# A change to a kernel

A Trainium2 kernel in raw Bass. Each change is traced through the code before it is run; then its result is given, and at the end why.

## The inputs

From the reference program:

~~~python
kernel_name = 'mk_conv_preact_d1_conv_nchw384_r2_1af4f1'
_drawn_inputs = setup_inputs
def setup_inputs(seed: int=0):
    np.random.seed(seed)
    _w = jnp.asarray
    def _rec_inputs():
        import jax
        import jax.numpy as jnp
        _gk = jax.random.key(seed)
        x = -0.0003483 + 1 * jax.random.normal(jax.random.fold_in(_gk, 1), (16, 192, 48, 48), jnp.float32)
        return x
    x = _rec_inputs()
    def _L0_conv_setup():
        import jax, jax.numpy as jnp
        import numpy as np
        EPS = 1e-12
        key = jax.random.key(seed)
        k1, k2, k3 = jax.random.split(key, 3)
        b, c, H, W = (16, 192, 48, 48)
        heads = 8
        x = jax.random.normal(k1, (b, c, H, W), dtype=jnp.float32)
        w_qkv = jax.random.normal(k2, (c, 3 * c), dtype=jnp.float32) / np.sqrt(c)
        temperature = jnp.ones((1, heads, 1, 1), dtype=jnp.float32)
        w_out = jax.random.normal(k3, (c, c), dtype=jnp.float32) / np.sqrt(c)
        b_out = jnp.zeros((c,), dtype=jnp.float32)
        return {'x': x, 'w_qkv': w_qkv, 'temperature': temperature, 'w_out': w_out, 'b_out': b_out}
    _L0_conv_all = _L0_conv_setup()
    _L0_conv_in = {k: v for k, v in _L0_conv_all.items() if k in ('w_qkv', 'temperature', 'w_out', 'b_out')}
    del _L0_conv_all
    return {'x': x, 'L0_conv_w_qkv': _L0_conv_in['w_qkv'], 'L0_conv_temperature': _L0_conv_in['temperature'], 'L0_conv_w_out': _L0_conv_in['w_out'], 'L0_conv_b_out': _L0_conv_in['b_out']}
def setup_inputs(seed=0):
    import zlib
    import numpy as np
    out = dict(_drawn_inputs(seed))
    spreads = {'L0_conv_temperature': (1.0, 0.2), 'L0_conv_b_out': (0.0, 0.1)}
    factors = {}
    for name, (base, spread) in spreads.items():
        noise = np.random.default_rng([zlib.crc32(name.encode()), seed]).standard_normal(out[name].shape)
        drawn = base * np.exp(spread * noise) if base else spread * noise
        out[name] = jnp.asarray(drawn.astype(out[name].dtype))
    for name, factor in factors.items():
        out[name] = (out[name] * factor).astype(out[name].dtype)
    return out
~~~

## The kernel

This version passes the check below. Parts that the changes do not touch are left out, as marked.

~~~python
from contextlib import ExitStack
import numpy as np
import concourse.bass as bass
from concourse import mybir
ALU = mybir.AluOpType
ACT = mybir.ActivationFunctionType
F32 = mybir.dt.float32
F16 = mybir.dt.float16
BF16 = mybir.dt.bfloat16
AX_X = mybir.AxisListType.X
P = 128
HEADS = 8
CG = 6
GN_EPS = 1e-5
NORM_EPS = 1e-12
NX = 3
TOK_RING = 3
GN_COL = 400
X_SCALE = 1 / 8
M_SCALE = 8.0
W_SCALE = 16.0
A_SCALE = 16.0
NORM_FACTOR = W_SCALE * X_SCALE ** 2
LOGIT_FACTOR = NORM_FACTOR / (W_SCALE ** 2 * X_SCALE ** 2)
M_EVAC = M_SCALE / (W_SCALE ** 2 * A_SCALE)
G_C, G_HL, G_B = 192, 256, 448
def slot_is_vector(j):
    return j % 3 == 2
def preact_attention(nc, x, w_qkv, temperature, w_out, b_out, ident, groups, headmask, out):
    B, C, H, W = x.shape
    N = H * W
    D = C // HEADS
    C1 = C - P
    PAIRS = B // 2
    SLOTS = N // P
    HC = C // 2
    NH = HEADS // 2
    HALF = N // 2
    TILE = 3 * N
    BLOCKS = [(c, min(512, N - c)) for c in range(0, N, 512)]
    NB = len(BLOCKS)
    OUTS = [(t, c, w) for t in (0, 2, 1) for c, w in BLOCKS]
    NO = len(OUTS)
    NV = sum(slot_is_vector(j) for j in range(SLOTS))
    NA = SLOTS - NV
    CHUNKS = [(t, hf) for hf in (0, 1) for t in (0, 2, 1)]
    NC_ = len(CHUNKS)
    assert C == 192 and N % P == 0 and (2 * NO) % 2 == 0 and SLOTS % 6 == 0 and PAIRS % 2 == 0
    x_d = x.rearrange("b c h w -> b c (h w)")
    o_d = out.rearrange("b c h w -> b c (h w)")
    with ExitStack() as ctx:
        def sb(name, shape, dt=F32):
            return ctx.enter_context(nc.sbuf_tensor(name, shape, dt))
        def sem(name):
            return ctx.enter_context(nc.semaphore(name))
        x_sb = sb("x_sb", [P, NX * TILE])
        h_sb = sb("h_sb", [P, 2, 3, N], F16)
        l_sb = sb("l_sb", [P, 2, 3, N], F16)
        xn = sb("xn", [P, 2, HALF])
        tok = sb("tok", [P, TOK_RING, 2, 384], F16)
        w0 = sb("w0", [P, 3 * C])
        w1 = sb("w1", [P, 3 * C])
# ... lines 63 to 79 left out
        bias = sb("bias", [P, 3])
# ... lines 81 to 96 left out
        pf = sb("pf", [P, 3, 2 * C])
        ph = sb("ph", [P, 3, 2 * C], F16)
        pl = sb("pl", [P, 3, 2 * C], F16)
# ... lines 100 to 121 left out
        g_ps = ctx.enter_context(nc.psum_tensor("g_ps", [P, 2, 512], F32))
        s_ps = ctx.enter_context(nc.psum_tensor("s_ps", [P, 2, 512], F32))
        t_ps = ctx.enter_context(nc.psum_tensor("t_ps", [P, 2, 1024], F16))
        o_ps = ctx.enter_context(nc.psum_tensor("o_ps", [P, 2, 512], F32))
# ... lines 126 to 131 left out
        stored = [sem(f"stored{t}") for t in range(3)]
# ... lines 133 to 138 left out
        h_ok = sem("h_ok")
        xn_ok = sem("xn_ok")
        l_ok = sem("l_ok")
# ... lines 142 to 155 left out
        ph_ok = sem("ph_ok")
        pl_ok = sem("pl_ok")
# ... lines 158 to 177 left out
        out_mm = sem("out_mm")
        out_ok = sem("out_ok")
        STAT, GVAR, NORM, SOFT, ATTN = 6, 4, 2, 5, 5
        def need(eng, s, value):
            if not isinstance(value, int) or value > 0:
                eng.wait_ge(s, value)
        class Chain:
            def __init__(self, eng, s, base, length):
                self.eng, self.s, self.base, self.length, self.n = eng, s, base, length, 0
            def then(self, ins):
                ins.then_inc(self.s, 1)
                self.n += 1
                assert self.n <= self.length
                if self.n < self.length:
                    self.eng.wait_ge(self.s, self.base + self.n)
        def xcol(q, t, c, n):
            return x_sb[:, bass.ds((q % NX) * TILE + t * N + c, n)]
        def for_pairs(eng, step):
            step(-1)
            with eng.Fori(0, PAIRS // 2 - 1, 1) as i:
                for off in (0, 1):
                    step(2 * i + off, off, i)
            step(PAIRS - 2)
            step(PAIRS - 1)
        block = ctx.enter_context(nc.Block())
        @block.sync
        def _(sp):
            def fixed(v):
                return v if isinstance(v, int) else sp.snap(v)
            def ends(q):
                at, image = [fixed((q % NX) * TILE + t * N) for t in range(3)], [fixed(2 * q + b) for b in (0, 1)]
                def tile(dram, t):
                    rows = [(slice(0, P), slice(0, P), t // 2)] if t != 1 else \
                        [(slice(C1 * b, C1 * b + C1), slice(P, C), b) for b in (0, 1)]
                    return [(x_sb[part, bass.ds(at[t], N)],
                             dram[bass.ds(image[b], 1), chan, :].rearrange("o c n -> (o c) n")) for part, chan, b in rows]
                return tile
            def load(tile, par, t):
                for chip, dram in tile(x_d, t):
                    sp.dma_start(chip, dram).then_inc(x_in[t][par], 16)
            def store(tile, t):
                for chip, dram in tile(o_d, t):
                    sp.dma_start(dram, chip).then_inc(stored[t], 16)
            def step(p, par, more):
                out_tile, done = ends(p), {t: fixed(p * NO + (k + 1) * NB) for k, t in enumerate((0, 2, 1))}
                in_tile, landed = ends(p + NX), {t: fixed((p + 1) * (32 if t == 1 else 16)) for t in range(3)}
                for t_out, t_in in ((0, None), (2, 0), (1, 2), (None, 1)):
                    if t_out is not None:
                        sp.wait_ge(out_ok, done[t_out])
                        store(out_tile, t_out)
                    if t_in is not None and more:
                        sp.wait_ge(stored[t_in], landed[t_in])
                        load(in_tile, 1 - par, t_in)
            for q in range(NX):
                if q == 2:
                    sp.wait_ge(bn_done, 3)
                for t in (0, 2, 1):
                    load(ends(q), q % 2, t)
            with sp.Fori(0, (PAIRS - NX) // 2, 1) as i:
                for off in (0, 1):
                    step(2 * i + off, off, True)
            for p in range((PAIRS - NX) // 2 * 2, PAIRS):
                step(p, p % 2, p + NX < PAIRS)
            for t in range(3):
                sp.wait_ge(stored[t], PAIRS * (32 if t == 1 else 16))
        @block.gpsimd
        def _(pool):
            def split(q, par, cs):
                for c in cs:
                    t, hf = CHUNKS[c]
                    pool.wait_ge(h_ok, q * NC_ + c + 1)
                    pool.wait_ge(xn_ok, q * NC_ + c + 1)
                    if c == 0:
                        need(pool, out_mm, (q - 1) * NO)
                    nc.gpsimd.tensor_tensor(l_sb[:, par, t, hf * HALF:hf * HALF + HALF], xn[:, c % 2, :],
                                            h_sb[:, par, t, hf * HALF:hf * HALF + HALF], ALU.subtract).then_inc(l_ok, 1)
            def group_power(q):
                pool.wait_ge(var_ok, q + 1)
                nc.gpsimd.tensor_tensor(grs[:, :], gvar[:, :], minus_half[:, :].to_broadcast([P, 3]), ALU.pow
                                        ).then_inc(grs_ok, 1)
            def norm_power(q):
                pool.wait_ge(n8_ok, q + 1)
                nc.gpsimd.tensor_tensor(r8[:, :], n8[:, :], minus_half[0:HC, :].to_broadcast([HC, 8]), ALU.pow
                                        ).then_inc(r8_ok, 1)
            def low_products(q):
                for k in range(3):
                    pool.wait_ge(ph_ok, 3 * q + k + 1)
                    nc.gpsimd.tensor_tensor(pl[:, k, :], pf[:, k, :], ph[:, k, :], ALU.subtract).then_inc(pl_ok, 1)
            def step(p, par=None, half=None):
                first = isinstance(p, int) and p < 0
                par = p % 2 if isinstance(p, int) else par
                if first:
                    group_power(0)
                    split(0, 0, range(NC_))
                more, norm_next = (not isinstance(p, int) or p + k < PAIRS for k in (1, 2))
                if norm_next:
                    group_power(p + 2)
                if more:
                    low_products(p + 1)
                if norm_next:
                    split(p + 2, par, range(2))
                if more:
                    norm_power(p + 1)
                if norm_next:
                    split(p + 2, par, range(2, NC_))
            pool.wait_ge(fills, 1)
            for_pairs(pool, step)
        @block.scalar
        def _(act):
            act.dma_start(st_grp, groups).then_inc(c_in, 16)
            act.dma_start(st_id, ident).then_inc(c_in, 16)
            act.dma_start(w0[:, :], w_qkv[0:P, :]).then_inc(c_in, 16)
            act.dma_start(w1[0:C1, :], w_qkv[P:C, :]).then_inc(c_in, 16)
            act.dma_start(w1[C1:P, :], w_qkv[P:C, :]).then_inc(c_in, 16)
            act.dma_start(mask[:, :], headmask).then_inc(c_in, 16)
            act.dma_start(st_wo, w_out.rearrange("(j p) c -> p j c", j=2)).then_inc(c_in, 16)
            with nc.allow_non_contiguous_dma(reason="biases and temperatures, once"):
                act.dma_start(bias[:, 0:1], b_out[0:P].rearrange("(p o) -> p o", o=1)).then_inc(c_in, 16)
                act.dma_start(bias[0:C1, 1:2], b_out[P:C].rearrange("(p o) -> p o", o=1)).then_inc(c_in, 16)
                act.dma_start(bias[C1:P, 1:2], b_out[P:C].rearrange("(p o) -> p o", o=1)).then_inc(c_in, 16)
                t_d = temperature.rearrange("a (j g) b c -> (a b c g) j", j=2)
                for g in range(NH):
                    act.dma_start(tmp2[g * D:g * D + D, :], t_d[g:g + 1, :].to_broadcast([D, 2])).then_inc(c_in, 16)
            def split(q, par, cs):
                for c in cs:
                    t, hf = CHUNKS[c]
                    if c == 0:
                        act.wait_ge(norm, (q + 1) * NORM)
                        need(act, out_mm, (q - 1) * NO)
                        if isinstance(q, int) and q == 0:
                            act.wait_ge(set_v, 2)
                    need(act, l_ok, q * NC_ + c - 1)
                    src = xcol(q, t, hf * HALF, HALF)
                    nc.scalar.activation(xn[:, c % 2, :], src, ACT.Identity,
                                         bias=rb[:, 1, t:t + 1], scale=rb[:, 0, t:t + 1]).then_inc(xn_ok, 1)
                    nc.scalar.activation(h_sb[:, par, t, hf * HALF:hf * HALF + HALF], src, ACT.Identity,
                                         bias=rb[:, 1, t:t + 1], scale=rb[:, 0, t:t + 1]).then_inc(h_ok, 1)
            def to_tok(q, j):
                act.wait_ge(tr_mm, q * SLOTS + j + 1)
                need(act, gram_mm, q * SLOTS + j + 1 - TOK_RING)
                nc.scalar.copy(tok[:, j % TOK_RING, :, :].rearrange("p b n -> p (b n)"), t_ps[:, j % 2, 0:768]
                               ).then_inc(tok_a, 1)
            def spread_norms(q):
                act.wait_ge(rq_mm, q + 1)
                nc.scalar.copy(rq[:, :, :].rearrange("p a c -> p (a c)"), s_ps[0:HC, 0, 0:4 * HC]).then_inc(rq_ok, 1)
            def exp(q):
                act.wait_ge(soft, (q + 1) * SOFT)
                nc.scalar.activation(ez[:, :, :], lz[:, :, :], ACT.Exp).then_inc(exp_ok, 1)
            def high_v(q):
                for b in (0, 1):
                    act.wait_ge(v_mm, 2 * q + b + 1)
                    nc.scalar.copy(vh[:, b, :], s_ps[0:HC, b, 0:2 * C]).then_inc(vh_ok, 1)
            def high_m(q):
                act.wait_ge(fills, 1)
                act.wait_ge(m_mm, 2 * q + 1)
                nc.scalar.mul(mh0[:, :, :].rearrange("p b c -> p (b c)"), s_ps[:, 0, 0:2 * C], M_EVAC).then_inc(mh_ok, 1)
                act.wait_ge(m_mm, 2 * q + 2)
                m1 = mh1[:, :, :].rearrange("p t c -> p (t c)")
                nc.scalar.mul(m1[0:C1, 0:C], s_ps[0:C1, 1, 0:C], M_EVAC)
                nc.scalar.mul(m1[C1:P, C:2 * C], s_ps[C1:P, 1, 0:C], M_EVAC).then_inc(mh_ok, 1)
            def small_gram(q):
                act.wait_ge(gram_mm, (q + 1) * SLOTS)
                for b in (0, 1):
                    nc.scalar.copy(e16[:, b, :], g_ps[:, b, G_C:512]).then_inc(e_ok, 1)
            def high_gram(q):
                for b in (0, 1):
                    act.wait_ge(gfull, 2 * q + b + 1)
                    nc.scalar.copy(q16[:, b, 0, :], g_ps[:, b, 0:256]).then_inc(gh_ok, 1)
            def high_t(q, k):
                src = g_ps[:, k, :] if k < 2 else s_ps[:, 0, :]
                act.wait_ge(t_mm, 3 * q + k + 1)
                nc.scalar.copy(tq[:, k, 0, :], src[:, 0:C]).then_inc(th_ok, 1)
            def high_p(q, k):
                act.wait_ge(pf_ok, 3 * q + k + 1)
                nc.scalar.copy(ph[:, k, :], pf[:, k, :]).then_inc(ph_ok, 1)
            LATE = 2
            def step(p, par=None, half=None):
                first = isinstance(p, int) and p < 0
                loop = not isinstance(p, int)
                par = p % 2 if not loop else par
                if first:
                    split(0, 0, range(NC_))
                gram, small = loop or p + 1 < PAIRS, not first
                late = {1: NC_ - 2, 4: NC_ - 1}
                for j in range(SLOTS):
                    if gram and not slot_is_vector(j):
                        to_tok(p + 1, j)
                    if gram and not first and j in late:
                        split(p + 1, 1 - par, [late[j]])
                    if small and j == 1:
                        spread_norms(p)
                    if small and j == 5:
                        exp(p)
                    if small and j == 10:
                        high_v(p)
                    if small and j == 13:
                        high_m(p)
                if gram:
                    small_gram(p + 1)
                    high_gram(p + 1)
                    high_t(p + 1, 0)
                    for k in (1, 2):
                        high_t(p + 1, k)
                        high_p(p + 1, k - 1)
                    high_p(p + 1, 2)
                if loop or p + 2 < PAIRS:
                    split(p + 2, par, range(NC_ - LATE))
            for_pairs(act, step)
        @block.vector
        def _(dve):
            V = nc.vector
# ... lines 389 to 416 left out
            dve.wait_ge(fills, 1)
            def low(dst, src, hi):
                return V.scalar_tensor_tensor(out=dst, in0=src, scalar=W_SCALE, in1=hi, op0=ALU.mult, op1=ALU.subtract)
            low(wl0[:, :], w0[:, qk], wh0[:, :])
# ... lines 421 to 427 left out
            wv_ps = s_ps[0:HC, 0, 0:2 * C].rearrange("p (j c) -> p j c", j=2)
            V.tensor_scalar(wvh[:, :, :], wv_ps, W_SCALE, None, ALU.mult).then_inc(set_v, 1)
            dve.wait_ge(set_v, 3)
            low(wvl[:, :, :], wv_ps, wvh[:, :, :]).then_inc(set_v, 1)
            def piece(q, par, half, k):
                t, (c, w) = (0, 2, 1)[k // NB], BLOCKS[k % NB]
                if k % NB == 0:
                    dve.wait_ge(x_in[t][par], (half + 1) * (32 if t == 1 else 16))
                ins = V.bn_stats(bnst[:, t, 6 * (k % NB):6 * (k % NB) + 6], xcol(q, t, c, w))
                if k % NB == NB - 1:
                    ins.then_inc(bn_done, 1)
            def channel_stats(q):
                dve.wait_ge(bn_done, 3 * q + 3)
                V.memset(msq[:, :], 0.0)
# ... lines 442 to 462 left out
            def scale_shift(q):
                dve.wait_ge(grs_ok, q + 1)
                need(dve, h_ok, q * NC_)
                ch = Chain(dve, norm, q * NORM, NORM)
                ch.then(V.tensor_scalar(rb[:, 0, :], grs[:, :], X_SCALE, None, ALU.mult))
                ch.then(V.scalar_tensor_tensor(out=rb[:, 1, :], in0=gsum[:, :, 0], scalar=-1.0, in1=rb[:, 0, :],
                                               op0=ALU.mult, op1=ALU.mult))
            def to_tok(q, j):
                dve.wait_ge(tr_mm, q * SLOTS + j + 1)
                need(dve, gram_mm, q * SLOTS + j + 1 - TOK_RING)
                V.tensor_copy(tok[:, j % TOK_RING, :, :].rearrange("p b n -> p (b n)"), t_ps[:, j % 2, 0:768]
                              ).then_inc(tok_v, 1)
            def norms(q):
                dve.wait_ge(nrm_mm, q + 1)
                V.tensor_scalar(n8[:, :], s_ps[0:HC, 0, 0:8], NORM_EPS ** 2 * NORM_FACTOR, None, ALU.max
                                ).then_inc(n8_ok, 1)
            def diagonals(q):
                dve.wait_ge(r8_ok, q + 1)
                V.tensor_tensor(dq[:, :, :], r8[:, 4:8].unsqueeze(2).to_broadcast([HC, 4, HC]),
                                id32[:, :].unsqueeze(1).to_broadcast([HC, 4, HC]), ALU.mult).then_inc(dq_ok, 1)
                V.tensor_tensor(rk[:, :], r8[:, 0:4], temp4[:, :], ALU.mult).then_inc(rk_ok, 1)
# ... lines 484 to 513 left out
            def low_v(q):
                for b in (0, 1):
                    dve.wait_ge(vh_ok, 2 * q + b + 1)
                    V.tensor_tensor(vl[:, b, :], s_ps[0:HC, b, 0:2 * C], vh[:, b, :], ALU.subtract).then_inc(vl_ok, 1)
            def low_m(q):
# ... lines 519 to 526 left out
                lowm(l1[C1:P, C:2 * C], s_ps[C1:P, 1, 0:C], h1[C1:P, C:2 * C]).then_inc(ml_ok, 1)
            def low_gram(q):
                for b in (0, 1):
                    dve.wait_ge(gh_ok, 2 * q + b + 1)
                    V.tensor_tensor(q16[:, b, 1, :], g_ps[:, b, 0:256], q16[:, b, 0, :], ALU.subtract
                                    ).then_inc(gl_ok, 1)
            def z_copy(q):
                dve.wait_ge(z_mm, q + 1)
                V.tensor_copy(z16[:, :, :].rearrange("p b c -> p (b c)"), z_ps).then_inc(z_ok, 1)
            def low_t(q, k):
                src = g_ps[:, k, :] if k < 2 else s_ps[:, 0, :]
                dve.wait_ge(th_ok, 3 * q + k + 1)
                w = (w0 if k < 2 else w1)[:, qk]
                V.tensor_tensor(pf[:, k, :], src[:, 0:2 * C], w, ALU.mult).then_inc(pf_ok, 1)
                V.tensor_tensor(tq[:, k, 1, :], src[:, 0:C], tq[:, k, 0, :], ALU.subtract).then_inc(tl_ok, 1)
            def result(q, par, n):
                t, c, w = OUTS[n]
                dve.wait_ge(out_mm, q * NO + n + 1)
                xs = xcol(q, t, c, w)
                V.scalar_tensor_tensor(out=xs, in0=o_ps[:, (par + n) % 2, 0:w], scalar=bias[:, t:t + 1], in1=xs,
                                       op0=ALU.add, op1=ALU.add).then_inc(out_ok, 1)
            def step(p, par=None, half=None):
                first = isinstance(p, int) and p < 0
                loop = not isinstance(p, int)
                if not loop:
                    par, half = p % 2, p // 2
                if first:
                    for k in range(3 * NB):
                        piece(0, 0, 0, k)
                    channel_stats(0)
                    group_variance(0)
                    scale_shift(0)
                gram, small, norm_next = loop or p + 1 < PAIRS, not first, loop or p + 2 < PAIRS
                pieces = list(range(3 * NB)) if norm_next else []
                if small:
                    diagonals(p)
                for j in range(SLOTS):
                    if gram and slot_is_vector(j):
                        to_tok(p + 1, j)
                    if small and j == 2:
                        softmax_in(p)
                    if small and j == 5:
                        softmax_out(p)
                    if small and j == 11:
                        low_v(p)
                    if small and j == 14:
                        low_m(p)
                    if j >= 6 and pieces:
                        piece(p + 2, par, half + 1, pieces.pop(0))
                for n in range(NO):
                    if small:
                        result(p, par, n)
                    if gram and n == 1:
                        low_gram(p + 1)
                    if pieces:
                        piece(p + 2, par, half + 1, pieces.pop(0))
                    if gram and n == 3:
                        z_copy(p + 1)
                    if norm_next and n == 4:
                        channel_stats(p + 2)
                    if norm_next and n == 6:
                        group_variance(p + 2)
                    if norm_next and n == 7:
                        scale_shift(p + 2)
                    if gram and n == 10:
                        norms(p + 1)
                    if gram and n in (5, 7, 8):
                        low_t(p + 1, {5: 0, 7: 1, 8: 2}[n])
            for_pairs(dve, step)
        @block.tensor
        def _(pe):
            def mm(dst, lhs, rhs, start, stop=False):
                return nc.tensor.matmul(dst, lhs, rhs, start=start, stop=stop, skip_group_check=True)
            pe.wait_ge(c_in, 16 * (10 + NH))
            for j in (0, 1):
                cols = slice(2 * C + HC * j, 2 * C + HC * j + HC)
                nc.tensor.transpose(s_ps[0:HC, 0, C * j:C * j + P], w0[:, cols], st_id)
                last = nc.tensor.transpose(s_ps[0:HC, 0, C * j + P:C * j + C], w1[0:C1, cols], st_id[0:C1, 0:C1])
            last.then_inc(wv_tr, 1)
            def group_sums(q):
                pe.wait_ge(stat, (q + 1) * STAT)
                for dst, srcs in ((0, ((0, 0), (1, 4))), (1, ((1, 1), (0, 2), (2, 3))), (2, ((2, 0), (1, 5)))):
                    for k, (src, g) in enumerate(srcs):
                        last = mm(s_ps[:, 1, GN_COL + 6 * dst:GN_COL + 6 * dst + 6], grp[:, g, :],
                                  parts[:, :, src, :], k == 0, k == len(srcs) - 1)
                last.then_inc(gn_mm, 1)
            def transposes(q, par, j):
                if j < 2:
                    need(pe, tok_v, q * NV)
                    need(pe, tok_a, q * NA)
                elif slot_is_vector(j - 2):
                    pe.wait_ge(tok_v, q * NV + (j - 2) // 3 + 1)
                else:
                    pe.wait_ge(tok_a, q * NA + (j - 2) - (j - 1) // 3 + 1)
                if j == 0:
                    pe.wait_ge(h_ok, q * NC_ + 3)
                    pe.wait_ge(l_ok, q * NC_ + 3)
                if j * P == HALF:
                    pe.wait_ge(h_ok, q * NC_ + 6)
                    pe.wait_ge(l_ok, q * NC_ + 6)
                bank = t_ps[:, j % 2, 0:768].rearrange("p (b n) -> p b n", b=2)
                px = slice(P * j, P * j + P)
                for b in (0, 1):
                    nc.tensor.transpose(bank[:, b, 0:P], h_sb[:, par, 2 * b, px], id16[:, :])
                    nc.tensor.transpose(bank[:, b, 256:384], l_sb[:, par, 2 * b, px], id16[:, :])
                nc.tensor.transpose(bank[:, :, P:P + C1], h_sb[:, par, 1, px], id16[:, :])
                nc.tensor.transpose(bank[:, :, P + C1:P + 2 * C1], l_sb[:, par, 1, px], id16[:, :]).then_inc(tr_mm, 1)
            def gram(q, j):
                if slot_is_vector(j):
                    pe.wait_ge(tok_v, q * NV + j // 3 + 1)
                else:
                    pe.wait_ge(tok_a, q * NA + j - (j + 1) // 3 + 1)
                if j == 0:
                    need(pe, tl_ok, 3 * q)
# ... lines 641 to 659 left out
            def gram_weights(q, ready):
                z = z16
                if not ready:
                    pe.wait_ge(gl_ok, 2 * q + 2)
                else:
                    pe.wait_ge(z_ok, q + 1)
                for b in (0, 1):
                    dst = g_ps[:, b, 0:2 * C]
                    hi, lo = (q16[:, b, i, 0:P] for i in (0, 1))
                    if not ready:
                        mm(dst, hi, wh0[:, :], True)
                        mm(dst, hi, wl0[:, :], False)
                        mm(dst, lo, wh0[:, :], False)
                    else:
                        mm(dst, z[:, b, 0:P], wh1[:, :], False)
                        mm(dst, z[:, b, 0:P], wl1[:, :], False, True).then_inc(t_mm, 1)
                if not ready:
                    need(pe, ml_ok, 2 * q)
                for k in (range(3, 5) if ready else range(3)):
                    for b in (0, 1):
                        dst = s_ps[C1 * b:C1 * b + C1, 0, 0:2 * C]
                        hi, lo = (q16[:, b, i, P:C] for i in (0, 1))
                        lhs, rhs = ((hi, wh0), (hi, wl0), (lo, wh0), (z[:, b, P:C], wh1), (z[:, b, P:C], wl1))[k]
                        last = mm(dst, lhs, rhs[:, :], k == 0, k == 4)
                if ready:
                    last.then_inc(t_mm, 1)
                    return
                for b in (0, 1):
                    for i in (0, 1):
                        rows = slice(C1 * i, C1 * i + C1)
                        nc.tensor.transpose(z_ps[rows, C * b:C * b + P], q16[:, b, i, P:C], id16[:, :])
                        last = nc.tensor.transpose(z_ps[rows, C * b + P:C * b + C], q16[0:C1, b, i, C:256],
                                                   id16[0:C1, 0:C1])
                last.then_inc(z_mm, 1)
# ... lines 694 to 715 left out
            def spread_norms(q):
                pe.wait_ge(dq_ok, q + 1)
                mm(s_ps[0:HC, 0, 0:4 * HC], mask[:, :], dq[:, :, :].rearrange("p a c -> p (a c)"), True, True
                   ).then_inc(rq_mm, 1)
# ... lines 720 to 729 left out
            def folded_weights(q):
                pe.wait_ge(vl_ok, 2 * q + 2)
                for b in (0, 1):
                    for j in (0, 1):
# ... lines 734 to 744 left out
                                      wo[:, j, P * b:P * b + C], j == 0 and k == 0, j == 1 and k == 2)
                last.then_inc(m_mm, 1)
            def result(q, par, n):
                t, c, w = OUTS[n]
                if n == 0:
                    pe.wait_ge(ml_ok, 2 * q + 2)
                if n >= 2:
                    pe.wait_ge(out_ok, q * NO + n - 1)
                dst = o_ps[:, (par + n) % 2, 0:w]
                h, l = (a[:, par, :, c:c + w] for a in (h_sb, l_sb))
                if t != 1:
                    b = t // 2
                    mm(dst, mh0[:, b, 0:P], h[:, t, :], True)
                    mm(dst, mh0[:, b, 0:P], l[:, t, :], False)
                    mm(dst, mh1[:, t, :], h[:, 1, :], False)
                    mm(dst, mh1[:, t, :], l[:, 1, :], False)
                    mm(dst, ml0[:, b, 0:P], h[:, t, :], False)
                    mm(dst, ml1[:, t, :], h[:, 1, :], False, True).then_inc(out_mm, 1)
                else:
                    mm(dst, mh1[:, 1, :], h[:, 1, :], True)
                    mm(dst, mh1[:, 1, :], l[:, 1, :], False)
                    mm(dst, ml1[:, 1, :], h[:, 1, :], False)
                    for k, (m, a) in enumerate(((mh0, h), (mh0, l), (ml0, h))):
                        for b in (0, 1):
                            last = mm(dst[C1 * b:C1 * b + C1, :], m[:, b, P:C], a[:, 2 * b, :], False, k == 2)
                    last.then_inc(out_mm, 1)
            def step(p, par=None, half=None):
                first = isinstance(p, int) and p < 0
                loop = not isinstance(p, int)
                par = p % 2 if not loop else par
                if first:
                    pe.wait_ge(set_v, 4)
                    pe.wait_ge(fills, 1)
                    group_sums(0)
                more, small, norm_next = loop or p + 1 < PAIRS, not first, loop or p + 2 < PAIRS
                if more:
                    transposes(p + 1, 1 - par, 0)
                    transposes(p + 1, 1 - par, 1)
                for j in range(SLOTS):
                    if more:
                        gram(p + 1, j)
                        if j + 2 < SLOTS:
                            transposes(p + 1, 1 - par, j + 2)
                    if small and j == 0:
                        spread_norms(p)
                    if small and j == 8:
                        attn_values(p)
                    if small and j == 11:
                        folded_weights(p)
                for n in range(NO):
                    if small:
                        result(p, par, n)
                    if more and n == 0:
                        finish_gram(p + 1)
                    if more and n == 2:
                        gram_weights(p + 1, False)
                    if more and n == 4:
                        gram_weights(p + 1, True)
                    if norm_next and n == 5:
                        group_sums(p + 2)
                    if more and n == 9:
                        norms_and_scores(p + 1)
            for_pairs(pe, step)
def constants():
    C, C1 = 192, 64
    channel = [np.arange(P), P + np.arange(P) % C1, np.arange(P)]
    image = [np.zeros(P, int), np.arange(P) // C1, np.ones(P, int)]
    grp = np.zeros((P, 6, P), np.float32)
    for n, (src, dst) in enumerate(((0, 0), (1, 1), (0, 1), (2, 1), (1, 0), (1, 2))):
# ... lines 814 to 818 left out
_INS = ['x', 'L0_conv_w_qkv', 'L0_conv_temperature', 'L0_conv_w_out', 'L0_conv_b_out']
_OUTS = [((16, 192, 48, 48), 'float32')]
def kernel(**inputs):
# ... lines 822 to 829 left out
    for name, a in given.items():
        arrays[f"in_{name}_dram"] = a
        args.append(nc.dram_tensor(f"in_{name}_dram", a.shape, _mybir.dt.from_np(a.dtype), kind="ExternalInput").ap())
    for i, (shape, dtype) in enumerate(_OUTS):
        dt = _mybir.dt.from_np(_np.dtype(dtype))
        args.append(nc.dram_tensor(f"out_{i}_dram", shape, dt, kind="ExternalOutput").ap())
# ... lines 836 to 840 left out
~~~

## The check

Each version is built for the chip and then run in the instruction-level simulator with its race detector on. The run must end, and the outputs must be finite and agree with the reference within bounds. A version can fail by a data race, a semaphore race, a deadlock, NaN or inf, wrong values, a read of memory that it has not written, or a refusal by the build. The simulator fills memory that was never written with NaN and refuses most reads of bytes that still belong to an earlier tile.

## Change 1, to the kernel above

~~~diff
--- before.py
+++ after.py
@@ -15,6 +15,7 @@
 NORM_EPS = 1e-12
 NX = 3
 TOK_RING = 3
+XN_RING = 3
 GN_COL = 400
 X_SCALE = 1 / 8
 M_SCALE = 8.0
@@ -24,6 +25,14 @@
 LOGIT_FACTOR = NORM_FACTOR / (W_SCALE ** 2 * X_SCALE ** 2)
 M_EVAC = M_SCALE / (W_SCALE ** 2 * A_SCALE)
 G_C, G_HL, G_B = 192, 256, 448
+PE_A = {2: ["spread"], 8: ["v"], 12: ["m"]}
+PE_B = {1: ["gram"], 3: ["w0"], 5: ["w1"], 6: ["sums"], 12: ["norms"]}
+ACT_A = {0: [6], 2: ["spread"], 3: [7], 5: ["exp"], 6: [8], 9: ["v"], 13: ["m"]}
+ACT_B = ["t0", "t1", "p0", "t2", "p1", "p2", 0, 1, 2, 3, 4, 5]
+POOL_B = ["power", "p0", "p1", "p2", 0, 1, 2, "norms", 3, 4, 5, 6, 7, 8]
+VEC_A = {0: ["diag"], 3: ["soft_in"], 6: ["soft_out"], 9: ["v"], 13: ["m"]}
+VEC_B = {1: ["gram"], 4: ["z"], 5: ["t0"], 6: ["t1", "stats"], 7: ["t2"], 8: ["var"], 9: ["scale"], 13: ["norms"]}
+BN_A, BN_B = {n: 1 for n in range(8, 18)}, {n: 1 for n in range(0, 5)}
 def slot_is_vector(j):
     return j % 3 == 2
 def preact_attention(nc, x, w_qkv, temperature, w_out, b_out, ident, groups, headmask, out):
@@ -35,17 +44,19 @@
     SLOTS = N // P
     HC = C // 2
     NH = HEADS // 2
-    HALF = N // 2
+    GROUPS = 3
+    GW = N // GROUPS
+    BW = GW // 2
     TILE = 3 * N
-    BLOCKS = [(c, min(512, N - c)) for c in range(0, N, 512)]
-    NB = len(BLOCKS)
-    OUTS = [(t, c, w) for t in (0, 2, 1) for c, w in BLOCKS]
+    BN = [(c, min(512, N - c)) for c in range(0, N, 512)]
+    NB = len(BN)
+    OUTS = [(t, g * GW + k * BW) for g in range(GROUPS) for t in (0, 2, 1) for k in (0, 1)]
     NO = len(OUTS)
     NV = sum(slot_is_vector(j) for j in range(SLOTS))
     NA = SLOTS - NV
-    CHUNKS = [(t, hf) for hf in (0, 1) for t in (0, 2, 1)]
+    CHUNKS = [(t, g) for g in range(GROUPS) for t in (0, 2, 1)]
     NC_ = len(CHUNKS)
-    assert C == 192 and N % P == 0 and (2 * NO) % 2 == 0 and SLOTS % 6 == 0 and PAIRS % 2 == 0
+    assert C == 192 and GW % P == 0 and SLOTS % 6 == 0 and PAIRS % 2 == 0
     x_d = x.rearrange("b c h w -> b c (h w)")
     o_d = out.rearrange("b c h w -> b c (h w)")
     with ExitStack() as ctx:
@@ -56,7 +67,7 @@
         x_sb = sb("x_sb", [P, NX * TILE])
         h_sb = sb("h_sb", [P, 2, 3, N], F16)
         l_sb = sb("l_sb", [P, 2, 3, N], F16)
-        xn = sb("xn", [P, 2, HALF])
+        xn = sb("xn", [P, XN_RING, GW])
         tok = sb("tok", [P, TOK_RING, 2, 384], F16)
         w0 = sb("w0", [P, 3 * C])
         w1 = sb("w1", [P, 3 * C])
@@ -204,35 +215,35 @@
         def _(sp):
             def fixed(v):
                 return v if isinstance(v, int) else sp.snap(v)
-            def ends(q):
-                at, image = [fixed((q % NX) * TILE + t * N) for t in range(3)], [fixed(2 * q + b) for b in (0, 1)]
-                def tile(dram, t):
-                    rows = [(slice(0, P), slice(0, P), t // 2)] if t != 1 else \
-                        [(slice(C1 * b, C1 * b + C1), slice(P, C), b) for b in (0, 1)]
-                    return [(x_sb[part, bass.ds(at[t], N)],
-                             dram[bass.ds(image[b], 1), chan, :].rearrange("o c n -> (o c) n")) for part, chan, b in rows]
-                return tile
-            def load(tile, par, t):
-                for chip, dram in tile(x_d, t):
+            def places(q):
+                return [[fixed((q % NX) * TILE + t * N + g * GW) for t in range(3)] for g in range(GROUPS)]
+            def images(q):
+                return [fixed(2 * q + b) for b in (0, 1)]
+            def ends(at, image, dram, t, c, n):
+                rows = [(slice(0, P), slice(0, P), t // 2)] if t != 1 else \
+                    [(slice(C1 * b, C1 * b + C1), slice(P, C), b) for b in (0, 1)]
+                return [(x_sb[part, bass.ds(at[t], n)],
+                         dram[bass.ds(image[b], 1), chan, c:c + n].rearrange("o c n -> (o c) n")) for part, chan, b in rows]
+            def load(at, image, par, t):
+                for chip, dram in ends(at[0], image, x_d, t, 0, N):
                     sp.dma_start(chip, dram).then_inc(x_in[t][par], 16)
-            def store(tile, t):
-                for chip, dram in tile(o_d, t):
-                    sp.dma_start(dram, chip).then_inc(stored[t], 16)
             def step(p, par, more):
-                out_tile, done = ends(p), {t: fixed(p * NO + (k + 1) * NB) for k, t in enumerate((0, 2, 1))}
-                in_tile, landed = ends(p + NX), {t: fixed((p + 1) * (32 if t == 1 else 16)) for t in range(3)}
-                for t_out, t_in in ((0, None), (2, 0), (1, 2), (None, 1)):
-                    if t_out is not None:
-                        sp.wait_ge(out_ok, done[t_out])
-                        store(out_tile, t_out)
-                    if t_in is not None and more:
-                        sp.wait_ge(stored[t_in], landed[t_in])
-                        load(in_tile, 1 - par, t_in)
+                at, image, done = places(p), images(p), [fixed(p * NO + 2 * k + 2) for k in range(3 * GROUPS)]
+                image_in = images(p + NX)
+                landed = {t: fixed((p + 1) * GROUPS * (32 if t == 1 else 16)) for t in range(3)}
+                for k, (t, g) in enumerate(CHUNKS):
+                    sp.wait_ge(out_ok, done[k])
+                    for chip, dram in ends(at[g], image, o_d, t, g * GW, GW):
+                        sp.dma_start(dram, chip).then_inc(stored[t], 16)
+                if more:
+                    for t in (0, 2, 1):
+                        sp.wait_ge(stored[t], landed[t])
+                        load(at, image_in, 1 - par, t)
             for q in range(NX):
                 if q == 2:
                     sp.wait_ge(bn_done, 3)
                 for t in (0, 2, 1):
-                    load(ends(q), q % 2, t)
+                    load(places(q), images(q), q % 2, t)
             with sp.Fori(0, (PAIRS - NX) // 2, 1) as i:
                 for off in (0, 1):
                     step(2 * i + off, off, True)
@@ -244,13 +255,12 @@
         def _(pool):
             def split(q, par, cs):
                 for c in cs:
-                    t, hf = CHUNKS[c]
+                    t, g = CHUNKS[c]
+                    cols = slice(g * GW, g * GW + GW)
                     pool.wait_ge(h_ok, q * NC_ + c + 1)
                     pool.wait_ge(xn_ok, q * NC_ + c + 1)
-                    if c == 0:
-                        need(pool, out_mm, (q - 1) * NO)
-                    nc.gpsimd.tensor_tensor(l_sb[:, par, t, hf * HALF:hf * HALF + HALF], xn[:, c % 2, :],
-                                            h_sb[:, par, t, hf * HALF:hf * HALF + HALF], ALU.subtract).then_inc(l_ok, 1)
+                    nc.gpsimd.tensor_tensor(l_sb[:, par, t, cols], xn[:, c % XN_RING, :], h_sb[:, par, t, cols],
+                                            ALU.subtract).then_inc(l_ok, 1)
             def group_power(q):
                 pool.wait_ge(var_ok, q + 1)
                 nc.gpsimd.tensor_tensor(grs[:, :], gvar[:, :], minus_half[:, :].to_broadcast([P, 3]), ALU.pow
@@ -259,10 +269,9 @@
                 pool.wait_ge(n8_ok, q + 1)
                 nc.gpsimd.tensor_tensor(r8[:, :], n8[:, :], minus_half[0:HC, :].to_broadcast([HC, 8]), ALU.pow
                                         ).then_inc(r8_ok, 1)
-            def low_products(q):
-                for k in range(3):
-                    pool.wait_ge(ph_ok, 3 * q + k + 1)
-                    nc.gpsimd.tensor_tensor(pl[:, k, :], pf[:, k, :], ph[:, k, :], ALU.subtract).then_inc(pl_ok, 1)
+            def low_product(q, k):
+                pool.wait_ge(ph_ok, 3 * q + k + 1)
+                nc.gpsimd.tensor_tensor(pl[:, k, :], pf[:, k, :], ph[:, k, :], ALU.subtract).then_inc(pl_ok, 1)
             def step(p, par=None, half=None):
                 first = isinstance(p, int) and p < 0
                 par = p % 2 if isinstance(p, int) else par
@@ -270,16 +279,15 @@
                     group_power(0)
                     split(0, 0, range(NC_))
                 more, norm_next = (not isinstance(p, int) or p + k < PAIRS for k in (1, 2))
-                if norm_next:
-                    group_power(p + 2)
-                if more:
-                    low_products(p + 1)
-                if norm_next:
-                    split(p + 2, par, range(2))
-                if more:
-                    norm_power(p + 1)
-                if norm_next:
-                    split(p + 2, par, range(2, NC_))
+                for what in POOL_B:
+                    if isinstance(what, int):
+                        if norm_next:
+                            split(p + 2, par, [what])
+                    elif what == "power":
+                        if norm_next:
+                            group_power(p + 2)
+                    elif more:
+                        norm_power(p + 1) if what == "norms" else low_product(p + 1, int(what[1]))
             pool.wait_ge(fills, 1)
             for_pairs(pool, step)
         @block.scalar
@@ -300,17 +308,18 @@
                     act.dma_start(tmp2[g * D:g * D + D, :], t_d[g:g + 1, :].to_broadcast([D, 2])).then_inc(c_in, 16)
             def split(q, par, cs):
                 for c in cs:
-                    t, hf = CHUNKS[c]
+                    t, g = CHUNKS[c]
                     if c == 0:
                         act.wait_ge(norm, (q + 1) * NORM)
-                        need(act, out_mm, (q - 1) * NO)
                         if isinstance(q, int) and q == 0:
                             act.wait_ge(set_v, 2)
-                    need(act, l_ok, q * NC_ + c - 1)
-                    src = xcol(q, t, hf * HALF, HALF)
-                    nc.scalar.activation(xn[:, c % 2, :], src, ACT.Identity,
+                    need(act, l_ok, q * NC_ + c + 1 - XN_RING)
+                    if t == 0:
+                        need(act, out_mm, (q - 2) * NO + (g + 1) * NO // GROUPS)
+                    src = xcol(q, t, g * GW, GW)
+                    nc.scalar.activation(xn[:, c % XN_RING, :], src, ACT.Identity,
                                          bias=rb[:, 1, t:t + 1], scale=rb[:, 0, t:t + 1]).then_inc(xn_ok, 1)
-                    nc.scalar.activation(h_sb[:, par, t, hf * HALF:hf * HALF + HALF], src, ACT.Identity,
+                    nc.scalar.activation(h_sb[:, par, t, g * GW:g * GW + GW], src, ACT.Identity,
                                          bias=rb[:, 1, t:t + 1], scale=rb[:, 0, t:t + 1]).then_inc(h_ok, 1)
             def to_tok(q, j):
                 act.wait_ge(tr_mm, q * SLOTS + j + 1)
@@ -350,38 +359,31 @@
             def high_p(q, k):
                 act.wait_ge(pf_ok, 3 * q + k + 1)
                 nc.scalar.copy(ph[:, k, :], pf[:, k, :]).then_inc(ph_ok, 1)
-            LATE = 2
             def step(p, par=None, half=None):
                 first = isinstance(p, int) and p < 0
                 loop = not isinstance(p, int)
                 par = p % 2 if not loop else par
                 if first:
                     split(0, 0, range(NC_))
-                gram, small = loop or p + 1 < PAIRS, not first
-                late = {1: NC_ - 2, 4: NC_ - 1}
+                gram, small, norm_next = loop or p + 1 < PAIRS, not first, loop or p + 2 < PAIRS
                 for j in range(SLOTS):
                     if gram and not slot_is_vector(j):
                         to_tok(p + 1, j)
-                    if gram and not first and j in late:
-                        split(p + 1, 1 - par, [late[j]])
-                    if small and j == 1:
-                        spread_norms(p)
-                    if small and j == 5:
-                        exp(p)
-                    if small and j == 10:
-                        high_v(p)
-                    if small and j == 13:
-                        high_m(p)
+                    for what in ACT_A.get(j, ()):
+                        if isinstance(what, int):
+                            if gram and not first:
+                                split(p + 1, 1 - par, [what])
+                        elif small:
+                            {"spread": spread_norms, "exp": exp, "v": high_v, "m": high_m}[what](p)
                 if gram:
                     small_gram(p + 1)
                     high_gram(p + 1)
-                    high_t(p + 1, 0)
-                    for k in (1, 2):
-                        high_t(p + 1, k)
-                        high_p(p + 1, k - 1)
-                    high_p(p + 1, 2)
-                if loop or p + 2 < PAIRS:
-                    split(p + 2, par, range(NC_ - LATE))
+                for what in ACT_B:
+                    if isinstance(what, int):
+                        if norm_next:
+                            split(p + 2, par, [what])
+                    elif gram:
+                        {"t": high_t, "p": high_p}[what[0]](p + 1, int(what[1]))
             for_pairs(act, step)
         @block.vector
         def _(dve):
@@ -430,7 +432,7 @@
             dve.wait_ge(set_v, 3)
             low(wvl[:, :, :], wv_ps, wvh[:, :, :]).then_inc(set_v, 1)
             def piece(q, par, half, k):
-                t, (c, w) = (0, 2, 1)[k // NB], BLOCKS[k % NB]
+                t, (c, w) = (0, 2, 1)[k // NB], BN[k % NB]
                 if k % NB == 0:
                     dve.wait_ge(x_in[t][par], (half + 1) * (32 if t == 1 else 16))
                 ins = V.bn_stats(bnst[:, t, 6 * (k % NB):6 * (k % NB) + 6], xcol(q, t, c, w))
@@ -539,11 +541,11 @@
                 w = (w0 if k < 2 else w1)[:, qk]
                 V.tensor_tensor(pf[:, k, :], src[:, 0:2 * C], w, ALU.mult).then_inc(pf_ok, 1)
                 V.tensor_tensor(tq[:, k, 1, :], src[:, 0:C], tq[:, k, 0, :], ALU.subtract).then_inc(tl_ok, 1)
-            def result(q, par, n):
-                t, c, w = OUTS[n]
+            def result(q, n):
+                (t, c), w = OUTS[n], BW
                 dve.wait_ge(out_mm, q * NO + n + 1)
                 xs = xcol(q, t, c, w)
-                V.scalar_tensor_tensor(out=xs, in0=o_ps[:, (par + n) % 2, 0:w], scalar=bias[:, t:t + 1], in1=xs,
+                V.scalar_tensor_tensor(out=xs, in0=o_ps[:, n % 2, 0:w], scalar=bias[:, t:t + 1], in1=xs,
                                        op0=ALU.add, op1=ALU.add).then_inc(out_ok, 1)
             def step(p, par=None, half=None):
                 first = isinstance(p, int) and p < 0
@@ -558,40 +560,29 @@
                     scale_shift(0)
                 gram, small, norm_next = loop or p + 1 < PAIRS, not first, loop or p + 2 < PAIRS
                 pieces = list(range(3 * NB)) if norm_next else []
-                if small:
-                    diagonals(p)
+                def partial(count):
+                    for _ in range(count if pieces else 0):
+                        piece(p + 2, par, half + 1, pieces.pop(0))
                 for j in range(SLOTS):
                     if gram and slot_is_vector(j):
                         to_tok(p + 1, j)
-                    if small and j == 2:
-                        softmax_in(p)
-                    if small and j == 5:
-                        softmax_out(p)
-                    if small and j == 11:
-                        low_v(p)
-                    if small and j == 14:
-                        low_m(p)
-                    if j >= 6 and pieces:
-                        piece(p + 2, par, half + 1, pieces.pop(0))
+                    for what in VEC_A.get(j, ()) if small else ():
+                        {"diag": diagonals, "soft_in": softmax_in, "soft_out": softmax_out, "v": low_v, "m": low_m}[what](p)
+                    partial(BN_A.get(j, 0))
                 for n in range(NO):
                     if small:
-                        result(p, par, n)
-                    if gram and n == 1:
-                        low_gram(p + 1)
-                    if pieces:
-                        piece(p + 2, par, half + 1, pieces.pop(0))
-                    if gram and n == 3:
-                        z_copy(p + 1)
-                    if norm_next and n == 4:
-                        channel_stats(p + 2)
-                    if norm_next and n == 6:
-                        group_variance(p + 2)
-                    if norm_next and n == 7:
-                        scale_shift(p + 2)
-                    if gram and n == 10:
-                        norms(p + 1)
-                    if gram and n in (5, 7, 8):
-                        low_t(p + 1, {5: 0, 7: 1, 8: 2}[n])
+                        result(p, n)
+                    for what in VEC_B.get(n, ()):
+                        if what in ("stats", "var", "scale"):
+                            if norm_next:
+                                {"stats": channel_stats, "var": group_variance, "scale": scale_shift}[what](p + 2)
+                        elif gram:
+                            if what[0] == "t":
+                                low_t(p + 1, int(what[1]))
+                            else:
+                                {"gram": low_gram, "z": z_copy, "norms": norms}[what](p + 1)
+                    partial(BN_B.get(n, 0))
+                assert not pieces
             for_pairs(dve, step)
         @block.tensor
         def _(pe):
@@ -618,12 +609,9 @@
                     pe.wait_ge(tok_v, q * NV + (j - 2) // 3 + 1)
                 else:
                     pe.wait_ge(tok_a, q * NA + (j - 2) - (j - 1) // 3 + 1)
-                if j == 0:
-                    pe.wait_ge(h_ok, q * NC_ + 3)
-                    pe.wait_ge(l_ok, q * NC_ + 3)
-                if j * P == HALF:
-                    pe.wait_ge(h_ok, q * NC_ + 6)
-                    pe.wait_ge(l_ok, q * NC_ + 6)
+                if j * P % GW == 0:
+                    pe.wait_ge(h_ok, q * NC_ + 3 * (j * P // GW) + 3)
+                    pe.wait_ge(l_ok, q * NC_ + 3 * (j * P // GW) + 3)
                 bank = t_ps[:, j % 2, 0:768].rearrange("p (b n) -> p b n", b=2)
                 px = slice(P * j, P * j + P)
                 for b in (0, 1):
@@ -745,12 +733,12 @@
                                       wo[:, j, P * b:P * b + C], j == 0 and k == 0, j == 1 and k == 2)
                 last.then_inc(m_mm, 1)
             def result(q, par, n):
-                t, c, w = OUTS[n]
+                (t, c), w = OUTS[n], BW
                 if n == 0:
                     pe.wait_ge(ml_ok, 2 * q + 2)
                 if n >= 2:
                     pe.wait_ge(out_ok, q * NO + n - 1)
-                dst = o_ps[:, (par + n) % 2, 0:w]
+                dst = o_ps[:, n % 2, 0:w]
                 h, l = (a[:, par, :, c:c + w] for a in (h_sb, l_sb))
                 if t != 1:
                     b = t // 2
@@ -785,25 +773,20 @@
                         gram(p + 1, j)
                         if j + 2 < SLOTS:
                             transposes(p + 1, 1 - par, j + 2)
-                    if small and j == 0:
-                        spread_norms(p)
-                    if small and j == 8:
-                        attn_values(p)
-                    if small and j == 11:
-                        folded_weights(p)
+                    for what in PE_A.get(j, ()) if small else ():
+                        {"spread": spread_norms, "v": attn_values, "m": folded_weights}[what](p)
                 for n in range(NO):
                     if small:
                         result(p, par, n)
-                    if more and n == 0:
-                        finish_gram(p + 1)
-                    if more and n == 2:
-                        gram_weights(p + 1, False)
-                    if more and n == 4:
-                        gram_weights(p + 1, True)
-                    if norm_next and n == 5:
-                        group_sums(p + 2)
-                    if more and n == 9:
-                        norms_and_scores(p + 1)
+                    for what in PE_B.get(n, ()):
+                        if what == "sums":
+                            if norm_next:
+                                group_sums(p + 2)
+                        elif more:
+                            if what[0] == "w":
+                                gram_weights(p + 1, what == "w1")
+                            else:
+                                {"gram": finish_gram, "norms": norms_and_scores}[what](p + 1)
             for_pairs(pe, step)
 def constants():
     C, C1 = 192, 64
~~~

### Trace

1. Hunks in order.
- Constants: `XN_RING = 3`, tables `PE_A/PE_B/ACT_A/ACT_B/POOL_B/VEC_A/VEC_B/BN_A/BN_B`.
- Geometry: thirds, `GW`, `BW`, `OUTS`, `CHUNKS`.
- `xn`: `[P, XN_RING, GW]`.
- Sync: `places`, `images`, `ends`, per-third stores on `stored[t]`, `landed` times GROUPS.
- Pool: `split` loses its `out_mm` wait, `low_product`, table order.
- Scalar: `split` waits on `l_ok` and `out_mm`, table order.
- Vector: `piece` uses BN, `result` uses bank `n % 2`, table order.
- PE: `transposes` waits, `result` bank, table order.

2. Numbers: N=2304, PAIRS=8, SLOTS=18, GW=768, BW=384, NO=18, NC_=9, NB=5. `xn` was 2·1152·4 = 9216 bytes per partition and is now 3·768·4 = 9216. A result is 384 fp32 = 1536 bytes, within one 2 KiB bank.

3. Does the xn ring protect its slots? Scalar waits `l_ok` for `q * NC_ + c + 1 - XN_RING`. At q=1, c=0 this is 7, which is chunk 6 of pair 0, slot 0, the slot reused. At c=8 it is 15, chunk 5, slot 2. Since 9 % 3 = 0, the numbering carries over pairs.

4. Is h_sb overwritten early? Pair q reuses the half of pair q-2. `need(act, out_mm, (q - 2) * NO + (g + 1) * NO // GROUPS)` asks, at q=2, for 6, 12, 18. OUTS is third-major, so six results cover all reads of third g. The wait sits at t=0, and chunks t=2 and t=1 follow on the same queue. In the loop at q=1, chunk 6 gives -18+18 = 0, not negative; at q=1 chunks 0 and 3 run in `step(-1)` with integers and are skipped.

5. Pool lost `need(pool, out_mm, (q - 1) * NO)`. The readers of l_sb are the same transposes and results. Pool waits `h_ok` of the same chunk, signalled only after Scalar's `out_mm` wait, so the order arrives through `h_ok`.

6. Transposes: `j * P % GW == 0` holds at j=0, 6, 12, asking 9q+3, 9q+6, 9q+9 of `h_ok` and `l_ok`. Late chunks 6, 7, 8 are issued by Scalar at j=0, 3, 6 of the next step; PE asks for 9q+9 in `transposes(.,12)` at its j=10. Pool needs chunks 6..8 only after `norms`, so `diagonals` is not held by them.

7. Are the A tables free of a cycle? PE `spread` follows `transposes(4)`, needing tok 2 from Vector, whose earlier task is only `diag`. Scalar `spread` at 2 precedes Vector `soft_in` at 3; `exp` at 5 precedes `soft_out` at 6. PE `v` at 8 needs tok 8 from Vector j=8; Scalar and Vector `v` are at 9. PE `m` at 12 needs tok 12; Scalar and Vector `m` follow at 13, after `to_tok(13)`. No edge points backward.

8. B tables. PE `gram` follows result 1; Scalar `high_gram` and Vector `low_gram` follow. PE w0 at 3, Vector z at 4, PE w1 at 5, Vector t0 at 5, t1 and stats at 6, t2 at 7. PE `sums` at 6 waits for stats, and Vector reaches them needing of PE nothing later than result 6, issued before `sums`. Var at 8 needs `gn_mm`; scale at 9 needs `h_ok` of 9(p+2), whose late chunks belong to the A phase. PE `norms` at 12, Vector `norms` at 13. Scalar chunk 0 needs scale, chunk 3 needs 12 results and `l_ok` of chunk 0, which Pool does before `norms`. This order closes too.

9. Vector now does t2 before var. `group_sums` writes s_ps bank 1; can PE write that bank in `norms_and_scores` while var reads it? In steady steps result 12 waits for 11 `out_ok`, hence Vector result 10, after var at 8. In `step(-1)` there are no results; Pool does `power` (after `var_ok`) before p0..p2, so a `pl_ok` wait would cover it. The waits of `norms_and_scores` are left out.

10. Output banks: `n % 2` with NO even. At n=0 bank 0 was last read by result 16 of the previous pair; PE waits `ml_ok` 2q+2, which Vector signals in the next step after those reads. For n>=2, `out_ok` of q·18+n-1 covers result n-2. `out_mm` and the banks agree on both engines.

11. Statistics: BN_A gives 10 pieces, BN_B 5, total 15 = 3·NB, the last at n=4, before stats at 6; `assert not pieces` holds, also for steps 6 and 7 with none. rb is rewritten after `h_ok` of all chunks of the previous pair, and each h activation follows its xn activation on Scalar's FIFO queue.

12. Sync: `done[k]` = 18p+2k+2 matches the order of CHUNKS. `landed` at p=0 is 48 for t=0, 2 and 96 for t=1, which are all stores so far, so no partial mixture can meet it. This matters because the Trainium skill's DMA page ("DMA: Bandwidth & Descriptors") says completion counts of DMAs sharing a semaphore can fill one another. `places(p)` serves pair p+3, since (p+3)%3 = p%3, and `1 - par` is its parity. The looped step makes more `snap` values (9+2+2+9+3 against 16 before); the Trainium skill does not say how many registers exist, so this stays a small build risk.

13. The last waits were not touched: `sp.wait_ge(stored[t], PAIRS * (32 if t == 1 else 16))` asks 128 and 256, while totals are now 384 and 768. Step 4 already waited for 5·48 = 240 and 480, so the last waits pass at once, and the stores of pairs 5, 6, 7 are not awaited by Sync. Does anything touch those bytes afterwards? No printed line reuses x_sb or reads the output, and each store is issued after its `out_ok`. No wait is ambiguous, as the value is already above 128. The weakness is at kernel end only: values are right if outstanding DMAs run out before outputs are read. Whether the end of the block drains them, or semaphores are cleared there, is not shown.

14. Step 12 found the loads correct though later: pieces of p+2 need a load issued after the stores of p-1, finished in step p-1's results, so no deadlock arises.

15. Weighing: no certain fault on memory, counts or order in printed code. The riskiest points are the stale final `stored` waits, possibly a semaphore or completion complaint, then the hidden bank use in step 9. The riskiest new access, the early rewrite of h_sb by thirds, is closed by `need(act, out_mm, (q - 2) * NO + (g + 1) * NO // GROUPS)`. The forecast is a pass with a real reservation over the final waits.

Verdict before the run: it passes the check (chance of passing: 66 in 100).

### Result

The version failed with a semaphore race.

~~~text
SemaphoreRace: The program ends on core 0 but no engine of the core is ordered after these semaphore increments. Wait for each on core 0 before the program ends (a plain Pool drain also waits for Pool's own DMAs):
  semaphore $110 stored0: SP (I-509) (incremented it to 256), SP (I-516) (incremented it to 272), SP (I-523) (incremented it to 288), 5 more, and last SP (I-565) (incremented it to 384)
  semaphore $111 stored1: SP (I-513) (incremented it to 496), SP (I-514) (incremented it to 512), SP (I-520) (incremented it to 528), 14 more, and last SP (I-570) (incremented it to 768)
  semaphore $112 stored2: SP (I-511) (incremented it to 256), SP (I-518) (incremented it to 272), SP (I-525) (incremented it to 288), 5 more, and last SP (I-567) (incremented it to 384)
~~~

## Trying a fix

Step 13 found this fault: the last `stored` waits still ask 128, 256 and 128, while `stored0` and `stored2` end at 384 and `stored1` at 768. The repair must wait for the full totals, which the factor `GROUPS` supplies.

~~~diff
--- before.py
+++ after.py
@@ -251,5 +251,5 @@
                 step(p, p % 2, p + NX < PAIRS)
             for t in range(3):
-                sp.wait_ge(stored[t], PAIRS * (32 if t == 1 else 16))
+                sp.wait_ge(stored[t], PAIRS * GROUPS * (32 if t == 1 else 16))
         @block.gpsimd
         def _(pool):
~~~

Each tile is stored in `GROUPS` parts, so 8 pairs give 384, 768 and 384. The new waits ask exactly these counts, which every store must reach, so Sync is ordered after all of them and cannot wait forever. No space or other count changes. The message named only `stored0`, `stored1` and `stored2`, at the program's end; a value error, hidden until now, is the remaining risk. Chance of passing: 90 in 100.

The patched version passed the check.

The run confirms that waiting for every store increment ends the semaphore race, and that the check then finds no second fault; the patched version was not run on a chip. The patch cures the fault: the new order covers only stores that nothing awaited. The change is kept whole, stores by thirds included, and the only thing given up is a program end that need not wait for the last stores. No other printed place needs the factor.

## Why change 1 failed

The deciding rule comes from the message: when the program ends, some engine has to be ordered after every DMA store's semaphore increment. Before the change, the closing `sp.wait_ge(stored[t], PAIRS * (32 if t == 1 else 16))` gave that order, because each tile was stored once per pair and the product was the true total. The Trainium skill's DMA page adds that only the full count means the data has landed. The unpatched program could end on a chip with stores still in flight; whether output would be lost there was not run.

The trace in hindsight. Step 13 reached the deciding place, and its arithmetic is right. The error was the judgement. "No wait is ambiguous, as the value is already above 128" treated a semaphore race as only a wait that can be met wrongly. DMA increments that no engine is ordered after at the program's end count as one too, and the printed final loop showed that no later wait counted the last stores.

Step 13 then left open whether the end of the block drains the stores. Step 15 put the stale waits first among the risks and even named a possible semaphore complaint, yet it claimed "no certain fault on memory, counts or order" and forecast a pass. That claim was false: a store total three times the final wait is a certain fault of count. The concern of step 9 about the `s_ps` bank and that of step 12 about registers name no second fault, since the same code stands in the patched version, which passed.

To carry over. When a change splits each DMA store into several, recompute every threshold on its semaphore, including the closing wait: where that wait is what orders an engine after the last stores, it must ask for the total of all increments, because under this check DMA increments that no engine is ordered after at program end are a semaphore race.
